# A change to a kernel

A Trainium2 kernel in raw Bass. Each change is traced through the code before it is run; then its result is given, and at the end why.

## The inputs

The reference program's inputs, by name, type and shape:

~~~text
x: float32 [2, 256, 128]
ctx_1024: float32 [2, 512, 128]
L0_attn_sink_bias: float32 []
L0_attn_Wq: float32 [128, 128]
L0_attn_bq: float32 [128]
L0_attn_Wk: float32 [32, 128]
L0_attn_bk: float32 [32]
L0_attn_Wv: float32 [32, 128]
L0_attn_bv: float32 [32]
L0_attn_Wo: float32 [128, 128]
L0_attn_bo: float32 [128]
L0_xattn_Wq: float32 [128, 128]
L0_xattn_Wk: float32 [128, 128]
L0_xattn_Wv: float32 [128, 128]
L0_xattn_Wo: float32 [128, 128]
L0_ffn_router_weight: float32 [8, 128]
L0_ffn_router_bias: float32 [8]
L0_ffn_gate_up_proj: float32 [8, 128, 512]
L0_ffn_gate_up_bias: float32 [8, 512]
L0_ffn_down_proj: float32 [8, 256, 128]
L0_ffn_down_bias: float32 [8, 128]
~~~

## The kernel

This version passes the check below. Parts that the changes do not touch are left out, as marked.

~~~python
import numpy as np
import concourse.bass as bass
from concourse import mybir
from contextlib import ExitStack
P = 128
B, S, D = 2, 256, 128
T = B * S
NT = T // P
SK = 512
NKT = SK // P
H1, KV, HD1, WIN = 8, 2, 16, 32
H2, HD2 = 16, 8
NE, FI = 8, 256
NC = FI // P
TERMS = 6
SLOTS = 8
NPARTS = 3
NPAIR = H2 // 2
QUADS = 4
UNITS = B * QUADS
STEPS = 4 * UNITS
LAG2 = 8
LAGV = 2
RING = 4
LAST = STEPS + LAG2 + LAGV + 1
NX = B * NE
AHEAD = 4
FFN_FROM = STEPS
EPS = 1e-5
ONES2 = float(np.uint32(0x3F803F80).view(np.float32))
MASKED = -1e30
STRIP = (P, P + WIN)
HB = (4, 3)
VC = 2 * HD1
Q_PARTS = (0, 0, 0, 1, 1, 2)
K_PARTS = (0, 1, 2, 0, 1, 0)
PACK1 = dict(ident=P, wq=P, wk=P, wv=P, bq=1, bk=1, sink=1, head=H1, wo=P, bv=P, bo=D)
PACK2 = dict(wq=P, wk=P, wv=P, wo=P, wr=NE, br=NE, gub=4 * NE, iota=NE)
def columns(pack):
    at, out = 0, {}
    for name, n in pack.items():
        out[name] = (at, at + n)
        at += n
    return out, at
def build(nc, x, ctxT, pack1, pack2, maskc, gu, dn, db, out):
    fp32, bf16, u32 = mybir.dt.float32, mybir.dt.bfloat16, mybir.dt.uint32
    ALU, ACT, AX = mybir.AluOpType, mybir.ActivationFunctionType, mybir.AxisListType
    c1, n1 = columns(PACK1)
    c2, n2 = columns(PACK2)
    with ExitStack() as ctx:
        def sb(name, shape, dt=fp32):
            return ctx.enter_context(nc.sbuf_tensor(name, shape, dt))
        def sem(name):
            return ctx.enter_context(nc.semaphore(name))
# ... lines 55 to 67 left out
        xnT = sb("xnT", [P, 3, T])
# ... lines 69 to 73 left out
        rmax1 = sb("rmax1", [P, NT, H1])
        sums1 = sb("sums1", [P, NT, H1])
        esink = sb("esink", [P, NT, H1])
        den1 = sb("den1", [P, NT, H1])
        rden1 = sb("rden1", [P, NT, H1])
        pT1 = sb("pT1", [P, 2, H1, P])
        pTs = sb("pTs", [WIN, H1, WIN])
        oT1 = sb("oT1", [P, 2, P])
        x1 = sb("x1", [P, NT, D])
        kparts = sb("kparts", [P, SLOTS, B * SK], bf16)
        qparts = sb("qparts", [P, SLOTS, T], bf16)
        kst = sb("kst", [P, NPAIR, B * SK], bf16)
        qst = sb("qst", [P, NPAIR, B, 2, S], bf16)
        vaug = sb("vaug", [P, B * NKT, H2, 32])
        m2 = sb("m2", [P, NT, H2])
        nmr = sb("nmr", [P, 2, 2, 2, 2])
        nmq = sb("nmq", [P, 2, 2, 2, HD2, 2], bf16)
        nmp = sb("nmp", [4 * HD2, 2, S], bf16)
        pT2 = sb("pT2", [P, RING, 4, S])
        kres = pT2[:, :, :, :].rearrange("p a b c -> p (a b c)")[:, 2 * H1 * STRIP[1]:2 * H1 * STRIP[1] + B * SK]
        pn1 = pT2[:, :, :, :].rearrange("p a b c -> p (a b c)")[:, 0:2 * H1 * STRIP[1]].rearrange("p (n h j) -> p n h j", n=2, h=H1)
        big = sb("big", [P, 14 * T])
        oq = sb("oq", [P, 2, S])
        rs2 = sb("rs2", [P, NT, H2])
        o2 = xs
        o2T = sb("o2T", [P, T])
        x2 = sb("x2", [P, NT, D])
        lg = sb("lg", [P, NT, NE])
        lmax = sb("lmax", [P, NT])
        ex = sb("ex", [P, NT, NE])
        esum = sb("esum", [P, NT])
# ... lines 105 to 122 left out
        gu_sb = wexp[:, 0:NE * 2 * FI].rearrange("p (e n) -> p e n", e=NE)
        dn_sb = wexp[:, NE * 2 * FI:].rearrange("p (e c d) -> p e c d", e=NE, c=NC)
        acc = xbo
        wcol = lambda name: w1[:, c1[name][0]:c1[name][1]]
        xcol = lambda name: w2[:, c2[name][0]:c2[name][1]]
        identf = wcol("ident")
        mask_at = (msk[:, 0:4 * P], msk[:, 4 * P:4 * P + 3 * STRIP[1]])
        identb = msk[:, 4 * P + 3 * STRIP[1]:]
        ps = ctx.enter_context(nc.psum_tensor("ps", [P, 8, 512], fp32))
        psb = lambda b: ps[:, b, :]
        d_x, d_w1, d_msk, d_ctx, d_w2, d_gu, d_dn = (sem(n) for n in
                                                     ("d_x", "d_w1", "d_msk", "d_ctx", "d_w2", "d_gu", "d_dn"))
        d_kst = [sem(f"d_kst{u}") for u in range(QUADS)]
        d_qst = [sem(f"d_qst{k}") for k in range(B * NPAIR)]
        d_nm = [sem(f"d_nm{u}") for u in range(UNITS)]
        d_out = sem("d_out")
        zeroed = sem("zeroed")
        ones_ready = sem("ones_ready")
        vzeroed = sem("vzeroed")
        chain = sem("chain")
        kmid_ready = sem("kmid_ready")
        var_ready, rstd_ready, xn_ready, xbo_ready = sem("var_ready"), sem("rstd_ready"), sem("xn_ready"), sem("xbo_ready")
        xnT_ps, xnT_ready = sem("xnT_ps"), sem("xnT_ready")
        kv2_ps = sem("kv2_ps")
        khi_ready, kres_ready, kparts_ready, vaug_ready = (sem("khi_ready"), sem("kres_ready"), sem("kparts_ready"), sem("vaug_ready"))
        qkv1_ps = sem("qkv1_ps")
        qT_ready, kT_ready, kexp_ready, vpad_ready = sem("qT_ready"), sem("kT_ready"), sem("kexp_ready"), sem("vpad_ready")
        s1_ps, negm1_ready, p1_ready, esink_ready, pn1_ready = (sem("s1_ps"), sem("negm1_ready"), sem("p1_ready"), sem("esink_ready"), sem("pn1_ready"))
        spill_ready = sem("spill_ready")
        pT1_ps, pT1a_ready, pT1b_ready = sem("pT1_ps"), sem("pT1a_ready"), sem("pT1b_ready")
        q2_ps, qhi_ready, qres_ready, qparts_ready = sem("q2_ps"), sem("qhi_ready"), sem("qres_ready"), sem("qparts_ready")
        s2_ps, m2_ready = sem("s2_ps"), sem("m2_ready")
        gu3_ready, th_ready, u3_ready, bup_ready = sem("gu3_ready"), sem("th_ready"), sem("u3_ready"), sem("bup_ready")
        nmq_ready = sem("nmq_ready")
        m7_full, m7_read = sem("m7_full"), sem("m7_read")
        st_ps, p2_ready = sem("st_ps"), sem("p2_ready")
        pv_step, oq_ready, oqT_ps, o2_ready = sem("pv_step"), sem("oq_ready"), sem("oqT_ps"), sem("o2_ready")
        lg_ps, lg_ready, ex_ready, cw_ready = sem("lg_ps"), sem("lg_ready"), sem("ex_ready"), sem("cw_ready")
        cwT_ps, cwT_ready, db_ps, acc_ready = sem("cwT_ps"), sem("cwT_ready"), sem("db_ps"), sem("acc_ready")
        g_ps, u_ps, g1_ready, sg_ready, u1_ready = sem("g_ps"), sem("u_ps"), sem("g1_ready"), sem("sg_ready"), sem("u1_ready")
        u2_ready, glu_ready, act_ready, dn_ps, dn_used = (sem("u2_ready"), sem("glu_ready"), sem("act_ready"), sem("dn_ps"), sem("dn_used"))
        block = ctx.enter_context(nc.Block())
        turned_at = lambda g: (g - LAG2 - LAGV - 4) // 4 if g >= LAG2 + LAGV + 4 and (g - LAG2 - LAGV) % 4 == 0 else None
        def uses_at(g):
            out = [("o1", 3), ("y1", 3)] if g == 3 else []
            if g % 4 == 0 and 4 <= g < STEPS + 4:
                out.append(("maxima", g // 4 - 1))
            if turned_at(g) is not None:
                out.append(("outputs", turned_at(g)))
            return out + [u for at, u in ((5, ("xn2", 1)), (6, ("q2", 1)), (27, ("o2T", 0)), (29, ("y2", 0)), (31, ("xn3", 0)),
                                          (33, ("router", 0)), (35, ("cwT", 0)), (37, ("bias", 0))) if at == g]
        chunk_at = {**{FFN_FROM + n: n for n in range(NC * AHEAD)}, **{41: 8, 43: 9}}
        CHUNKS_IN_STEPS = len(chunk_at)
        LATE = {10: ("o2T", 1), 11: ("y2", 1), 14: ("xn3", 1), 15: ("router", 1), 20: ("cwT", 1), 21: ("bias", 1)}
        Y2_CHUNK, ROUTER_CHUNK = (n for n in sorted(LATE) if LATE[n][0] in ("y2", "router"))
        USES = [("q1", 0), ("o1", 0), ("y1", 0), ("o1", 1), ("y1", 1), ("xn2", 0), ("q2", 0), ("o1", 2), ("y1", 2)] + [u for g in range(LAST + 1) for u in uses_at(g)] + [LATE[n] for n in sorted(LATE)]
        use = {u: k for k, u in enumerate(USES)}
        heads_of_bank = lambda k: [(i, min(i + HB[k], H1)) for i in range(0, H1, HB[k])]
        s1_bank = lambda t: (0, 2, 0, 4)[t]
        s2_bank = lambda g: 2 - 2 * (g % 2)
        M7 = 7
        unit = lambda u: (u // QUADS, u % QUADS)
        @block.sync
        def _(sp):
# ... lines 187 to 194 left out
            sp.wait_ge(kparts_ready, 4)
            sp.wait_ge(ones_ready, 1)
            for pair in range(NPAIR):
                sp.dma_start(kst[:, pair, :], kparts[2 * pair * HD2:2 * (pair + 1) * HD2, :, :]).then_inc(d_kst[pair // 2], 16)
            def stack_queries(b, pairs):
                sp.wait_ge(qparts_ready, 2 * (b + 1))
                sp.wait_ge(m7_read, use["q2", b] + 1)
                sp.wait_ge(ones_ready, 2)
                sp.wait_ge(zeroed, 4)
                for pair in pairs:
                    for s in range(2):
                        h = 2 * pair + s
                        sp.dma_start(qst[64 * s:64 * (s + 1), pair, b, s, :],
                                     qparts[h * HD2:(h + 1) * HD2, :, b * S:(b + 1) * S]).then_inc(d_qst[b * NPAIR + pair], 16)
            def stack_maxima(u):
                b, quad = unit(u)
                sp.wait_ge(m7_read, use["maxima", u] + 1)
                for s in range(2):
                    sp.dma_start(qst[64 * s + TERMS:64 * (s + 1):SLOTS, 2 * quad:2 * quad + 2, b, s, :],
                                 nmp[2 * HD2 * s:2 * HD2 * (s + 1), u % 2, :]).then_inc(d_nm[u], 16)
            stack_queries(0, range(NPAIR))
            stack_maxima(0)
            stack_maxima(1)
            stack_queries(1, range(0, 4))
            stack_maxima(2)
            stack_queries(1, range(4, NPAIR))
            for u in range(3, UNITS):
                stack_maxima(u)
            for b in range(B):
                sp.wait_ge(acc_ready, 2 * (b + 1))
                sp.dma_start(out[b * S:(b + 1) * S, :].rearrange("(t p) d -> p t d", p=P), acc[:, 2 * b:2 * b + 2, :]).then_inc(d_out, 16)
            sp.wait_ge(d_out, 16 * B)
        def gate_times_up(pool, n):
            pool.wait_ge(g1_ready, n + 1)
            pool.wait_ge(u3_ready, n + 1)
            if n >= 2:
                pool.wait_ge(act_ready, n - 1)
            nc.gpsimd.tensor_tensor(gu3[:, n % 2, :], g1[:, n % 2, :], u3[:, n % 2, :], ALU.mult).then_inc(gu3_ready, 1)
        @block.gpsimd
        def _(pool):
            nc.gpsimd.memset(mhalf[:, :], -0.5).then_inc(zeroed, 1)
            nc.gpsimd.memset(vaug[:, :, :, :], 0.0).then_inc(zeroed, 1)
            pool.wait_ge(var_ready, 1)
            pool.wait_ge(zeroed, 2)
            nc.gpsimd.tensor_tensor(rstd[:, 0, :], veps[:, 0, :], mhalf[:, :], ALU.pow).then_inc(rstd_ready, 1)
            nc.gpsimd.memset(vaug[:, :, :, HD2:HD2 + 1], 1.0).then_inc(zeroed, 1)
            nc.gpsimd.memset(kparts[:, TERMS:SLOTS, :].rearrange("p a b -> p (a b)").bitcast(fp32), ONES2).then_inc(ones_ready, 1)
            nc.gpsimd.memset(qparts[:, TERMS:SLOTS, :].rearrange("p a b -> p (a b)").bitcast(fp32), 0.0).then_inc(ones_ready, 1)
            nc.gpsimd.memset(nmq[:, :, :, :, :, :].rearrange("p a b c d e -> p (a b c d e)").bitcast(fp32), 0.0).then_inc(ones_ready, 1)
            nc.gpsimd.memset(qst[:, :, :, :, :].rearrange("p a b c d -> p (a b c d)").bitcast(fp32), 0.0).then_inc(zeroed, 1)
            pool.wait_ge(d_x, 16)
            pool.wait_ge(d_w1, 16)
            nc.gpsimd.tensor_tensor(xbo[:, :, :], xs[:, :, :], wcol("bo").unsqueeze(1).to_broadcast([P, NT, D]), ALU.add).then_inc(xbo_ready, 1)
            pool.wait_ge(kres_ready, 1)
            nc.gpsimd.tensor_copy(kparts[:, 1, :], kres[:, :]).then_inc(kmid_ready, 1)
            nc.gpsimd.tensor_copy(kparts[:, 4, :], kres[:, :]).then_inc(kparts_ready, 1)
            pool.wait_ge(kmid_ready, 1)
            nc.gpsimd.tensor_tensor(kparts[:, 2, :], kres[:, :], kparts[:, 1, :], ALU.subtract).then_inc(kparts_ready, 1)
            pool.wait_ge(d_w2, 16)
            nc.gpsimd.tensor_scalar(bup[:, :], xcol("gub"), 1.0, None, ALU.add).then_inc(bup_ready, 1)
            for k, (n, b) in enumerate(((1, 0), (1, 1), (2, 0), (2, 1))):
                if k == 3:
                    for chunk in range(Y2_CHUNK):
                        gate_times_up(pool, chunk)
                pool.wait_ge(var_ready, 2 + k)
                nc.gpsimd.tensor_tensor(rstd[:, n, 2 * b:2 * b + 2], veps[:, n, 2 * b:2 * b + 2], mhalf[:, 0:2], ALU.pow).then_inc(rstd_ready, 1)
            for n in range(Y2_CHUNK, NX * NC):
                gate_times_up(pool, n)
        @block.scalar
        def _(act):
            act.dma_start(ctx_sb[:, :], ctxT).then_inc(d_ctx, 16)
            act.dma_start(w2[:, :], pack2).then_inc(d_w2, 16)
            act.wait_ge(xnT_ps, 1)
            nc.scalar.activation(xnT[:, 0, :], psb(6), ACT.Copy).then_inc(xnT_ready, 1)
            act.wait_ge(qkv1_ps, 1)
            nc.scalar.activation(kT[:, :], psb(0), ACT.Identity, bias=wcol("bk")).then_inc(kT_ready, 1)
            def context_keys():
                act.wait_ge(kv2_ps, 1)
                for c in range(2):
                    nc.scalar.activation(kparts[:, 0, c * 512:(c + 1) * 512], psb(5 + c), ACT.Copy).then_inc(khi_ready, 1)
            def context_values():
                act.wait_ge(khi_ready, 2)
                for j, term in enumerate((3, 5)):
                    nc.scalar.activation(kparts[:, term, :], kparts[:, 0, :], ACT.Copy).then_inc(kparts_ready, 1)
                act.wait_ge(kv2_ps, 2)
                act.wait_ge(zeroed, 3)
                for c in range(2):
                    nc.scalar.activation(vaug[:, 4 * c:4 * c + 4, :, 0:HD2],
                                         psb(5 + c).rearrange("p (t h d) -> p t h d", t=4, d=HD2), ACT.Copy).then_inc(vaug_ready, 1)
            def softmax1(t):
                k = t % 2
                act.wait_ge(negm1_ready, t + 1)
                for i, (h0, h1) in enumerate(heads_of_bank(k)):
                    for h in range(h0, h1):
                        src = ps[:, s1_bank(t) + i, (h - h0) * STRIP[k]:(h - h0 + 1) * STRIP[k]]
                        if t >= 2 and h == 0:
                            act.wait_ge(pn1_ready, t - 1)
                        nc.scalar.activation(p1[:, k, h, 0:STRIP[k]], src, ACT.Exp, bias=negm1[:, t, h:h + 1],
                                             accum_out=sums1[:, t, h:h + 1]).then_inc(p1_ready, 1)
                nc.scalar.activation(esink[:, t, :], negm1[:, t, :], ACT.Exp, bias=wcol("sink")).then_inc(esink_ready, 1)
            def pT1_half(t):
                act.wait_ge(pT1_ps, t + 1)
                if t >= 2:
                    act.wait_ge(m7_full, use["o1", t - 2] + 1)
                nc.scalar.activation(pT1[:, t % 2, 0:4, :], psb(s1_bank(t)).rearrange("p (h q) -> p h q", h=4), ACT.Copy).then_inc(pT1a_ready, 1)
            def turn1(t):
                act.wait_ge(m7_full, use["o1", t] + 1)
                nc.scalar.activation(oT1[:, t % 2, :], ps[:, M7, 0:P], ACT.Copy).then_inc(m7_read, 1)
            def single(kind, b):
                k = use[kind, b]
                cols = slice(b * S, (b + 1) * S)
                if kind in ("xn2", "o2T", "xn3"):
                    dst = {"xn2": xnT[:, 1, cols], "o2T": o2T[:, cols], "xn3": xnT[:, 2, cols]}[kind]
                    act.wait_ge(m7_full, k + 1)
                    nc.scalar.activation(dst, ps[:, M7, 0:S], ACT.Copy).then_inc(m7_read, 1)
                if kind == "q2":
                    act.wait_ge(m7_full, k + 1)
                    nc.scalar.activation(qparts[:, 0:3, cols], ps[:, M7, 0:S].unsqueeze(1).to_broadcast([P, 3, S]), ACT.Copy).then_inc(qhi_ready, 1)
                if kind == "router":
                    act.wait_ge(lg_ready, b + 1)
                    nc.scalar.activation(ex[:, 2 * b:2 * b + 2, :], lg[:, 2 * b:2 * b + 2, :], ACT.Exp).then_inc(ex_ready, 1)
            softmax1(0)
# ... lines 317 to 328 left out
            turn1(2)
            def exponentials(g):
                if g >= RING:
                    act.wait_ge(pv_step, g - RING + 1)
                for pair in range(2):
                    n = 2 * g + pair
                    act.wait_ge(st_ps, n + 1)
                    nc.scalar.activation(pT2[:, g % RING, 2 * pair:2 * pair + 2, :],
                                         psb(4 + n % 2).rearrange("p (s q) -> p s q", s=2), ACT.Exp,
                                         scale=float(HD2) ** -0.5).then_inc(p2_ready, 1)
            def out_quad(u):
                act.wait_ge(pv_step, 4 * u + 4)
                if u >= 2:
                    act.wait_ge(m7_full, use["outputs", u - 2] + 1)
                nc.scalar.activation(oq[:, u % 2, :], ps[:, 6, 0:S], ACT.Copy).then_inc(oq_ready, 1)
            def expert_half(n):
                bias_u = bup[:, 4 * (n // NC % NE) + NC + n % NC:4 * (n // NC % NE) + NC + n % NC + 1]
                act.wait_ge(u_ps, n + 1)
                if n == 0:
                    act.wait_ge(bup_ready, 1)
                if n >= 2:
                    act.wait_ge(u3_ready, n - 1)
                nc.scalar.activation(u1[:, n % 2, :], ps[:, 2 + n % 2, 0:S], ACT.Identity, bias=bias_u).then_inc(u1_ready, 1)
                act.wait_ge(g1_ready, n + 1)
                if n >= 2:
                    act.wait_ge(act_ready, n - 1)
                nc.scalar.activation(th[:, n % 2, :], g1[:, n % 2, :], ACT.Tanh, scale=0.5 * 1.702).then_inc(th_ready, 1)
            for g in range(LAST + 1):
                if LAG2 <= g < STEPS + LAG2:
                    exponentials(g - LAG2)
                if g == 2:
                    pT1_half(3)
                if g == 3:
                    turn1(3)
                if g >= LAG2 + LAGV and (g - LAG2 - LAGV) % 4 == 3:
                    out_quad((g - LAG2 - LAGV) // 4)
                for kind, k in uses_at(g):
                    if kind not in ("maxima", "outputs", "o1", "y1"):
                        single(kind, k)
                if g in chunk_at:
                    expert_half(chunk_at[g])
            for n in range(CHUNKS_IN_STEPS, NX * NC):
                if n in LATE:
                    single(*LATE[n])
                expert_half(n)
        @block.vector
        def _(dve):
            links = [0]
            def link(ins):
                links[0] += 1
                ins.then_inc(chain, 1)
                dve.wait_ge(chain, links[0])
            def moments(n, src, tiles):
                for t in tiles:
                    links[0] += 1
                    nc.vector.bn_stats(stats[:, n, t, :], src[:, t, :]).then_inc(chain, 1)
                dve.wait_ge(chain, links[0])
                for t in tiles:
                    last = nc.vector.bn_aggr(mv[:, n, t, :], stats[:, n, t, :])
                link(last)
                tt = slice(tiles[0], tiles[-1] + 1)
                nc.vector.tensor_scalar(veps[:, n, tt], mv[:, n, tt, 1], EPS, None, ALU.add).then_inc(var_ready, 1)
            def normalise(n, src, tiles, k):
                dve.wait_ge(rstd_ready, k)
                for t in tiles:
                    nc.vector.tensor_scalar(xn[:, n, t, :], src[:, t, :], mv[:, n, t, 0:1], rstd[:, n, t:t + 1],
                                            ALU.subtract, ALU.mult).then_inc(xn_ready, 1)
            tiles_of = lambda b: range(2 * b, 2 * b + 2)
            nc.vector.memset(vpad[:, :, :, :], 0.0).then_inc(vzeroed, 1)
# ... lines 398 to 401 left out
            dve.wait_ge(d_w1, 16)
            dve.wait_ge(m7_full, use["q1", 0] + 1)
            nc.vector.tensor_scalar(qT[:, :], psb(M7), wcol("bq"), float(HD1) ** -0.5, ALU.add, ALU.mult).then_inc(m7_read, 1)
            dve.wait_ge(kT_ready, 1)
            def spread_keys(b):
                cols = slice(b * S, (b + 1) * S)
                for h in range(H1):
                    nc.vector.tensor_scalar(kexp[:, h, cols], kT[:, cols], w1[:, c1["head"][0] + h:c1["head"][0] + h + 1], None, ALU.mult).then_inc(kexp_ready, 1)
            by_pair = lambda v: v.rearrange("p h c -> p (h c)").rearrange("p (g k d) -> p g k d", k=4, d=HD1)[:, :, 0:4:3, :]
            rows = lambda v: v.rearrange("p (g r d) -> p g r d", r=2, d=HD1)
# ... lines 412 to 418 left out
            def context_keys():
                dve.wait_ge(khi_ready, 2)
                link(nc.vector.tensor_tensor(kres[:, 0:512], psb(5), kparts[:, 0, 0:512], ALU.subtract))
                nc.vector.tensor_tensor(kres[:, 512:1024], psb(6), kparts[:, 0, 512:1024], ALU.subtract).then_inc(kres_ready, 1)
            def maxima1(t):
                k = t % 2
                dve.wait_ge(s1_ps, t + 1)
                if k == 0:
                    link(nc.vector.tensor_reduce(rmax1[:, t, :], ps[:, s1_bank(t):s1_bank(t) + 2, :].rearrange("p b (h j) -> p (b h) j", h=4), AX.X, ALU.max))
                else:
                    a = s1_bank(t)
                    nc.vector.tensor_reduce(rmax1[:, t, 0:6].rearrange("p (b h) -> p b h", b=2),
                                            ps[:, a:a + 2, 0:3 * STRIP[1]].rearrange("p b (h j) -> p b h j", h=3), AX.X, ALU.max)
                    link(nc.vector.tensor_reduce(rmax1[:, t, 6:8], ps[:, a + 2, 0:2 * STRIP[1]].rearrange("p (h j) -> p h j", h=2), AX.X, ALU.max))
                nc.vector.tensor_scalar(negm1[:, t, :], rmax1[:, t, :], wcol("sink"), -1.0, ALU.max, ALU.mult).then_inc(negm1_ready, 1)
            def normalise_p(t):
                k = t % 2
# ... lines 436 to 441 left out
                nc.vector.tensor_tensor(pn1[:, k, :, 0:STRIP[k]], p1[:, k, :, 0:STRIP[k]],
                                        rden1[:, t, :].unsqueeze(2).to_broadcast([P, H1, STRIP[k]]), ALU.mult).then_inc(pn1_ready, 1)
                if k == 1:
                    dve.wait_ge(pn1_ready, t + 1)
                    if t == 3:
                        dve.wait_ge(m7_full, use["o1", 1] + 1)
                    nc.vector.transpose(pTs[:, :, :], pn1[0:WIN, 1, :, 0:WIN]).then_inc(spill_ready, 1)
            def pT1_half(t):
                dve.wait_ge(pT1_ps, t + 1)
                if t >= 2:
                    dve.wait_ge(m7_full, use["o1", t - 2] + 1)
                nc.vector.tensor_copy(pT1[:, t % 2, 4:8, :], psb(s1_bank(t) + 1).rearrange("p (h q) -> p h q", h=4)).then_inc(pT1b_ready, 1)
            def residual1(t):
                dve.wait_ge(m7_full, use["y1", t] + 1)
                dve.wait_ge(xbo_ready, 1)
                nc.vector.tensor_tensor(x1[:, t, :], ps[:, M7, P:2 * P], xbo[:, t, :], ALU.add).then_inc(m7_read, 1)
            def single(kind, b):
                k = use[kind, b]
                cols = slice(b * S, (b + 1) * S)
                tt = slice(2 * b, 2 * b + 2)
                if kind == "q2":
                    dve.wait_ge(qhi_ready, b + 1)
                    link(nc.vector.tensor_tensor(qres[:, cols], ps[:, M7, 0:S], qparts[:, 0, cols], ALU.subtract))
                    nc.vector.tensor_copy(qparts[:, 3, cols], qres[:, cols]).then_inc(qparts_ready, 1)
                    nc.vector.tensor_copy(qparts[:, 4, cols], qres[:, cols]).then_inc(qparts_ready, 1)
                    dve.wait_ge(qparts_ready, 2 * b + 1)
                    nc.vector.tensor_tensor(qparts[:, 5, cols], qres[:, cols], qparts[:, 3, cols], ALU.subtract).then_inc(m7_read, 1)
                if kind == "y2":
                    dve.wait_ge(m7_full, k + 1)
                    nc.vector.tensor_tensor(x2[:, tt, :], ps[:, M7, 0:S].rearrange("p (t d) -> p t d", t=2), x1[:, tt, :], ALU.add).then_inc(m7_read, 1)
                    dve.wait_ge(m7_read, k + 1)
                    moments(2, x2, tiles_of(b))
                if kind == "router":
                    dve.wait_ge(m7_full, k + 1)
                    br = xcol("br").unsqueeze(1).to_broadcast([P, 2, NE])
                    nc.vector.tensor_tensor(lg[:, tt, :], ps[:, M7, 0:2 * NE].rearrange("p (t e) -> p t e", e=NE), br, ALU.add).then_inc(m7_read, 1)
                    dve.wait_ge(m7_read, k + 1)
                    link(nc.vector.tensor_reduce(lmax[:, tt], lg[:, tt, :], AX.X, ALU.max))
                    nc.vector.tensor_tensor(lg[:, tt, :], lg[:, tt, :], lmax[:, tt].unsqueeze(2).to_broadcast([P, 2, NE]), ALU.subtract).then_inc(lg_ready, 1)
                if kind == "cwT":
                    dve.wait_ge(m7_full, k + 1)
                    nc.vector.tensor_copy(cwT[:, cols], ps[0:NE, M7, 0:S]).then_inc(m7_read, 1)
                if kind == "bias":
                    dve.wait_ge(m7_full, k + 1)
                    nc.vector.tensor_tensor(acc[:, tt, :], ps[:, M7, 0:S].rearrange("p (t d) -> p t d", t=2), x2[:, tt, :], ALU.add).then_inc(m7_read, 1)
            def top_two(b):
                tt = slice(2 * b, 2 * b + 2)
# ... lines 489 to 503 left out
                for k in range(2):
                    last = nc.vector.tensor_tensor(hw[:, k, tt, :], hit[:, k, tt, :], top[:, tt, k:k + 1].to_broadcast([P, 2, NE]), ALU.mult)
                link(last)
                nc.vector.tensor_tensor(cw[:, tt, :], hw[:, 0, tt, :], hw[:, 1, tt, :], ALU.add).then_inc(cw_ready, 1)
                dve.wait_ge(cw_ready, b + 1)
                link(nc.vector.tensor_scalar(cwh[:, tt, :], cw[:, tt, :], 0.5, None, ALU.mult))
            maxima1(0)
            spread_keys(1)
            maxima1(1)
            context_keys()
            normalise_p(0)
            pT1_half(0)
            normalise_p(1)
            residual1(0)
            pT1_half(1)
            residual1(1)
            dve.wait_ge(m7_read, use["y1", 1] + 1)
            moments(1, x1, tiles_of(0))
            normalise(1, x1, tiles_of(0), 2)
            maxima1(2)
            single("q2", 0)
            def split_max(u):
                b, quad = unit(u)
                m = m2[:, 2 * b:2 * b + 2, 4 * quad:4 * quad + 4].rearrange("p i (g s) -> p i s g", s=2)
                k = u % 2
                if u >= 2:
                    dve.wait_ge(m7_full, use["maxima", u - 2] + 1)
                else:
                    dve.wait_ge(ones_ready, 3)
                link(nc.vector.tensor_scalar(nmq[:, k, :, :, 0, :], m, -1.0, None, ALU.mult))
                for i in range(2):
                    last = nc.vector.scalar_tensor_tensor(nmr[:, k, i, :, :], m[:, i, :, :], -1.0, nmq[:, k, i, :, 0, :], ALU.mult, ALU.subtract)
                link(last)
                link(nc.vector.tensor_copy(nmq[:, k, :, :, 1, :], nmr[:, k, :, :, :]))
                nc.vector.tensor_tensor(nmq[:, k, :, :, 2, :], nmr[:, k, :, :, :], nmq[:, k, :, :, 1, :], ALU.subtract).then_inc(nmq_ready, 1)
            def max_rows(u):
                dve.wait_ge(m7_full, use["maxima", u] + 1)
                if u >= 2:
                    dve.wait_ge(d_nm[u - 2], 16 * 2)
                nc.vector.tensor_copy(nmp[:, u % 2, :], ps[0:4 * HD2, M7, 0:S]).then_inc(m7_read, 1)
            def head_outputs(u):
                b, quad = unit(u)
                dve.wait_ge(m7_full, use["outputs", u] + 1)
                o = ps[:, M7, 0:S].rearrange("p (i k c) -> p i k c", i=2, c=32)
                link(nc.vector.reciprocal(rs2[:, 2 * b:2 * b + 2, 4 * quad:4 * quad + 4], o[:, :, :, HD2]))
                nc.vector.tensor_tensor(o2[:, 2 * b:2 * b + 2, 32 * quad:32 * quad + 32].rearrange("p i (k d) -> p i k d", d=HD2),
                                        o[:, :, :, 0:HD2],
                                        rs2[:, 2 * b:2 * b + 2, 4 * quad:4 * quad + 4].unsqueeze(3).to_broadcast([P, 2, 4, HD2]),
                                        ALU.mult).then_inc(m7_read, 1)
            def expert_half(n):
                bias_g = w2[:, c2["gub"][0] + 4 * (n // NC % NE) + n % NC:c2["gub"][0] + 4 * (n // NC % NE) + n % NC + 1]
                dve.wait_ge(g_ps, n + 1)
                nc.vector.tensor_scalar(g1[:, n % 2, :], ps[:, n % 2, 0:S], bias_g, 7.0, ALU.add, ALU.min).then_inc(g1_ready, 1)
                dve.wait_ge(u1_ready, n + 1)
                nc.vector.tensor_scalar(u3[:, n % 2, :], u1[:, n % 2, :], -6.0, 8.0, ALU.max, ALU.min).then_inc(u3_ready, 1)
                if n >= 1:
                    activate(n - 1)
            def expert_chunk(n):
                expert_half(n)
                if n % NC == NC - 1 and n // NC >= AHEAD:
                    combine(n // NC - AHEAD)
            def activate(n):
                m, c = n // NC, n % NC
                dve.wait_ge(gu3_ready, n + 1)
                dve.wait_ge(th_ready, n + 1)
                if m >= AHEAD and c == 0:
                    dve.wait_ge(dn_ps, m - AHEAD + 1)
                nc.vector.scalar_tensor_tensor(act_sb[:, m % AHEAD, c, :], th[:, n % 2, :], 1.0, gu3[:, n % 2, :], ALU.add, ALU.mult).then_inc(act_ready, 1)
            def combine(m):
                b, e = m // NE, m % NE
                dve.wait_ge(dn_ps, m + 1)
                if e == 0:
                    dve.wait_ge(m7_read, use["bias", b] + 1)
                else:
                    dve.wait_ge(dn_used, 2 * (m - b))
                for t in tiles_of(b):
                    nc.vector.scalar_tensor_tensor(acc[:, t, :], ps[:, 4 + m % 2, (t % 2) * D:(t % 2 + 1) * D], cwh[:, t, e:e + 1], acc[:, t, :],
                                                   ALU.mult, ALU.add).then_inc(acc_ready if e == NE - 1 else dn_used, 1)
            def row_maxima(g):
                b, quad = unit(g // 4)
                qt, pair = 2 * b + g % 4 // 2, 2 * quad + g % 2
                dve.wait_ge(s2_ps, g + 1)
                nc.vector.tensor_reduce(m2[:, qt, 2 * pair:2 * pair + 2], ps[:, s2_bank(g):s2_bank(g) + 2, :], AX.X, ALU.max).then_inc(m2_ready, 1)
            maxima1(3)
            normalise_p(2)
            row_maxima(0)
            pT1_half(2)
            normalise_p(3)
            residual1(2)
            for g in range(LAST + 1):
                if g < STEPS:
                    if g >= 1:
                        row_maxima(g)
                    if g % 4 == 3:
                        dve.wait_ge(m2_ready, g + 1)
                        split_max(g // 4)
                if g == 2:
                    pT1_half(3)
                if g == 3:
                    residual1(3)
                    dve.wait_ge(m7_read, use["y1", 3] + 1)
                    moments(1, x1, tiles_of(1))
                if g == 4:
                    normalise(1, x1, tiles_of(1), 3)
                for kind, k in uses_at(g):
                    if kind == "maxima":
                        max_rows(k)
                    elif kind == "outputs":
                        head_outputs(k)
                    elif kind not in ("o1", "y1"):
                        single(kind, k)
                if g == 30:
                    normalise(2, x2, tiles_of(0), 4)
                if g == 34:
                    top_two(0)
                if g in chunk_at:
                    expert_chunk(chunk_at[g])
            for n in range(CHUNKS_IN_STEPS, NX * NC):
                if n in LATE:
                    single(*LATE[n])
                expert_chunk(n)
                if n == Y2_CHUNK:
                    normalise(2, x2, tiles_of(1), 5)
                if n == ROUTER_CHUNK:
                    top_two(1)
            activate(NX * NC - 1)
            for m in range(NX - AHEAD, NX):
                combine(m)
        @block.tensor
        def _(pe):
# ... lines 634 to 639 left out
            pe.wait_ge(xnT_ready, 1)
            mm(psb(M7), wcol("wq"), xnT[:, 0, :], start=True, stop=True).then_inc(m7_full, 1)
            mm(psb(0), wcol("wk"), xnT[:, 0, :], start=True, stop=True).then_inc(qkv1_ps, 1)
            for t in range(NT):
# ... lines 644 to 648 left out
            def context_keys():
                pe.wait_ge(d_ctx, 16)
                pe.wait_ge(d_w2, 16)
                pe.wait_ge(vpad_ready, B + NT)
                for c in range(2):
                    last = mm(psb(5 + c), xcol("wk"), ctx_sb[:, c * 512:(c + 1) * 512], start=True, stop=True)
                last.then_inc(kv2_ps, 1)
            def context_values():
                pe.wait_ge(kres_ready, 1)
                for k in range(B * NKT):
                    last = mm(ps[:, 5 + k // 4, (k % 4) * P:(k % 4 + 1) * P], ctx_sb[:, k * P:(k + 1) * P], xcol("wv"), start=True, stop=True)
                last.then_inc(kv2_ps, 1)
# ... lines 661 to 675 left out
            def strip_transposes(t):
                k, a = t % 2, s1_bank(t)
                pe.wait_ge(pn1_ready, t + 1)
                for h in range(H1):
                    last = nc.tensor.transpose(ps[:, a + h // 4, (h % 4) * P:(h % 4 + 1) * P], pn1[:, k, h, STRIP[k] - P:STRIP[k]], identf)
                last.then_inc(pT1_ps, 1)
            def strip_output(t):
                k = t % 2
                pe.wait_ge(pT1a_ready, t + 1)
                pe.wait_ge(pT1b_ready, t + 1)
                pe.wait_ge(m7_read, use["o1", t])
                if k == 1:
                    pe.wait_ge(spill_ready, t // 2 + 1)
# ... lines 689 to 692 left out
                if k == 1:
                    for odd in range(2):
                        for r in range(0, P, VC):
                            h = 2 * (r // VC) + odd
                            last = mm(ps[r:r + VC, M7, 0:WIN], vspill[:, t // 2, h, :], pTs[:, h, :], start=False, stop=bool(odd))
                last.then_inc(m7_full, 1)
                pe.wait_ge(m7_read, use["y1", t])
                mm(ps[:, M7, P:2 * P], oT1[:, k, :], wcol("wo"), start=True, stop=True).then_inc(m7_full, 1)
            def single(kind, b):
                k = use[kind, b]
                pe.wait_ge(m7_read, k)
                two = range(2)
                at = lambda j: ps[:, M7, j * P:(j + 1) * P]
                if kind == "xn2":
                    pe.wait_ge(xn_ready, NT + 2 * b + 2)
                    last = [nc.tensor.transpose(at(j), xn[:, 1, 2 * b + j, :], identf) for j in two][-1]
                if kind == "q2":
                    last = mm(ps[:, M7, 0:S], xcol("wq"), xnT[:, 1, b * S:(b + 1) * S], start=True, stop=True)
                if kind == "maxima":
                    pe.wait_ge(nmq_ready, b + 1)
                    last = [mm(ps[0:4 * HD2, M7, j * P:(j + 1) * P], nmq[:, b % 2, j, :, :, :].rearrange("p s j g -> p (s j g)"), identb,
                               start=True, stop=True) for j in two][-1]
                if kind == "outputs":
                    pe.wait_ge(oq_ready, b + 1)
                    last = [nc.tensor.transpose(at(j), oq[:, b % 2, j * P:(j + 1) * P], identf) for j in two][-1]
                if kind == "o2T":
                    last = [nc.tensor.transpose(at(j), o2[:, 2 * b + j, :], identf) for j in two][-1]
                if kind == "y2":
                    last = [mm(at(j), o2T[:, (2 * b + j) * P:(2 * b + j + 1) * P], xcol("wo"), start=True, stop=True) for j in two][-1]
                if kind == "xn3":
                    pe.wait_ge(xn_ready, 2 * NT + 2 * b + 2)
                    last = [nc.tensor.transpose(at(j), xn[:, 2, 2 * b + j, :], identf) for j in two][-1]
                if kind == "router":
                    last = [mm(ps[:, M7, j * NE:(j + 1) * NE], xnT[:, 2, (2 * b + j) * P:(2 * b + j + 1) * P], xcol("wr"), start=True, stop=True) for j in two][-1]
                if kind == "cwT":
                    pe.wait_ge(cw_ready, b + 1)
                    last = [nc.tensor.transpose(ps[0:NE, M7, j * P:(j + 1) * P], cw[:, 2 * b + j, :], identf) for j in two][-1]
                if kind == "bias":
                    pe.wait_ge(d_dn, 32)
                    last = [mm(at(j), cwT[:, (2 * b + j) * P:(2 * b + j + 1) * P], db_sb[:, :], start=True, stop=True) for j in two][-1]
                last.then_inc(m7_full, 1)
            pe.wait_ge(d_msk, 16)
            pe.wait_ge(m7_read, use["q1", 0] + 1)
            pe.wait_ge(kexp_ready, H1)
            strip_scores(0)
# ... lines 738 to 750 left out
            def row_scores(g):
                b, quad = unit(g // 4)
                qt, pair = g % 4 // 2, 2 * quad + g % 2
                if g % 4 == 0:
                    pe.wait_ge(d_kst[quad], 16 * 2)
                if g % 4 < 2:
                    pe.wait_ge(d_qst[b * NPAIR + pair], 16 * 2)
                if g >= 2:
                    pe.wait_ge(m2_ready, g - 1)
                else:
                    pe.wait_ge(pT1a_ready, 2 + g)
# ... lines 762 to 765 left out
            def key_scores(g):
                b, quad = unit(g // 4)
                k0 = b * SK + g % 4 * P
                for pair in range(2):
                    n = 2 * g + pair
                    if n >= 2:
                        pe.wait_ge(p2_ready, n - 1)
                    else:
                        pe.wait_ge(pT1a_ready, NT)
                        pe.wait_ge(pT1b_ready, NT)
                    mm(psb(4 + n % 2), kst[:, 2 * quad + pair, k0:k0 + P], qst[:, 2 * quad + pair, b, :, :],
                       start=True, stop=True).then_inc(st_ps, 1)
            def weighted_values(g):
                b, quad = unit(g // 4)
                step = g % 4
                if step == 0:
                    if g >= 4:
                        pe.wait_ge(oq_ready, g // 4)
                pe.wait_ge(p2_ready, 2 * g + 2)
                for k in range(4):
                    last = mm(ps[32 * k:32 * k + 32, 6, 0:S], vaug[:, b * NKT + step, 4 * quad + k, :], pT2[:, g % RING, k, :],
                              start=(step == 0), stop=(step == NKT - 1))
                last.then_inc(pv_step, 1)
            def up(n):
                m, c = n // NC, n % NC
                b, e = m // NE, m % NE
                if n >= 2:
                    pe.wait_ge(g1_ready, n - 1)
                else:
                    pe.wait_ge(m2_ready, STEPS)
                mm(ps[:, n % 2, 0:S], gu_sb[:, e, c * P:(c + 1) * P], xnT[:, 2, b * S:(b + 1) * S], start=True, stop=True).then_inc(g_ps, 1)
                if n >= 2:
                    pe.wait_ge(u1_ready, n - 1)
                mm(ps[:, 2 + n % 2, 0:S], gu_sb[:, e, FI + c * P:FI + (c + 1) * P], xnT[:, 2, b * S:(b + 1) * S], start=True, stop=True).then_inc(u_ps, 1)
            def down(m):
                b, e = m // NE, m % NE
                pe.wait_ge(act_ready, NC * (m + 1))
                if m < 2:
                    pe.wait_ge(d_dn, 32)
                    pe.wait_ge(p2_ready, 2 * STEPS)
                if m >= 2:
                    if (m - 2) % NE == NE - 1:
                        pe.wait_ge(acc_ready, 2 * ((m - 2) // NE + 1))
                    else:
                        pe.wait_ge(dn_used, 2 * (m - 1 - (m - 2) // NE))
                for j in range(2):
# ... lines 812 to 815 left out
            def chunk(n):
                if n % NC == 0 and n // NC >= AHEAD:
                    down(n // NC - AHEAD)
                up(n)
# ... lines 820 to 822 left out
            for g in range(LAST + 1):
# ... lines 824 to 829 left out
                if LAG2 <= g < STEPS + LAG2:
                    if (g - LAG2) % 4 == 0:
                        pe.wait_ge(d_nm[(g - LAG2) // 4], 16 * 2)
                    key_scores(g - LAG2)
                if LAG2 + LAGV <= g < STEPS + LAG2 + LAGV:
# ... lines 835 to 848 left out
def kernel(**inputs):
# ... lines 850 to 868 left out
    masks = [np.tile(np.where(ok, 0.0, MASKED), (1, n)) for ok, n in ((first, HB[0]), (second, HB[1]))]
# ... lines 870 to 876 left out
    args = [nc.dram_tensor(k, v.shape, mybir.dt.from_np(v.dtype), kind="ExternalInput").ap() for k, v in arrays.items()]
    out = nc.dram_tensor("out", (T, D), mybir.dt.float32, kind="ExternalOutput").ap()
# ... lines 879 to 882 left out
~~~

## The check

Each version is built for the chip and then run in the instruction-level simulator with its race detector on. The run must end, and the outputs must be finite and agree with the reference within bounds. A version can fail by a data race, a semaphore race, a deadlock, NaN or inf, wrong values, a read of memory that it has not written, or a refusal by the build. The simulator fills memory that was never written with NaN and refuses most reads of bytes that still belong to an earlier tile. The race detector takes semaphore waits and drains, with what follows from them, as order. Queue order serves between TensorE's matmuls and transposes, except in the row-tile case below; on another engine it does not order a compute instruction's write after an earlier compute instruction's read, whatever the distance. It also counts as data races, when nothing orders them, two engines on one PSUM bank and 32-partition quadrant, reads included; two matmuls from different row tiles of one tiling mode into one bank and quadrant; and two Pool instructions in which different Q7 cores both read or both write the same 16 partitions, the cores being counted from each operand's start partition. A wait on an engine's compute instruction covers its earlier compute instructions. Most reads of SBUF or PSUM bytes last written under another tensor's name are refused, padding included.

## Change 1, to the kernel above

~~~diff
--- before.py
+++ after.py
@@ -86,7 +86,8 @@
         qst = sb("qst", [P, NPAIR, B, 2, S], bf16)
         vaug = sb("vaug", [P, B * NKT, H2, 32])
         m2 = sb("m2", [P, NT, H2])
-        nmr = sb("nmr", [P, 2, 2, 2, 2])
+        nmf = sb("nmf", [P, 2, 2, 2])
+        nmr = sb("nmr", [P, 2, 2, 2])
         nmq = sb("nmq", [P, 2, 2, 2, HD2, 2], bf16)
         nmp = sb("nmp", [4 * HD2, 2, S], bf16)
         pT2 = sb("pT2", [P, RING, 4, S])
@@ -140,6 +141,7 @@
         ones_ready = sem("ones_ready")
         vzeroed = sem("vzeroed")
         chain = sem("chain")
+        pchain = sem("pchain")
         kmid_ready = sem("kmid_ready")
         var_ready, rstd_ready, xn_ready, xbo_ready = sem("var_ready"), sem("rstd_ready"), sem("xn_ready"), sem("xbo_ready")
         xnT_ps, xnT_ready = sem("xnT_ps"), sem("xnT_ready")
@@ -165,7 +167,7 @@
         turned_at = lambda g: (g - LAG2 - LAGV - 4) // 4 if g >= LAG2 + LAGV + 4 and (g - LAG2 - LAGV) % 4 == 0 else None
         def uses_at(g):
             out = [("o1", 3), ("y1", 3)] if g == 3 else []
-            if g % 4 == 0 and 4 <= g < STEPS + 4:
+            if g % 4 == 1 and 4 <= g < STEPS + 4:
                 out.append(("maxima", g // 4 - 1))
             if turned_at(g) is not None:
                 out.append(("outputs", turned_at(g)))
@@ -224,6 +226,24 @@
                 sp.wait_ge(acc_ready, 2 * (b + 1))
                 sp.dma_start(out[b * S:(b + 1) * S, :].rearrange("(t p) d -> p t d", p=P), acc[:, 2 * b:2 * b + 2, :]).then_inc(d_out, 16)
             sp.wait_ge(d_out, 16 * B)
+        def split_max(pool, u):
+            b, quad = unit(u)
+            m = m2[:, 2 * b:2 * b + 2, 4 * quad:4 * quad + 4].rearrange("p i (g s) -> p i s g", s=2)
+            k = u % 2
+            pool.wait_ge(m2_ready, 4 * (u + 1))
+            if u == 0:
+                pool.wait_ge(ones_ready, 3)
+            if u >= 2:
+                pool.wait_ge(m7_full, use["maxima", u - 2] + 1)
+            nc.gpsimd.tensor_scalar(nmf[:, :, :, :], m, -1.0, None, ALU.mult).then_inc(pchain, 1)
+            pool.wait_ge(pchain, 4 * u + 1)
+            nc.gpsimd.tensor_copy(nmq[:, k, :, :, 0, :], nmf[:, :, :, :]).then_inc(pchain, 1)
+            pool.wait_ge(pchain, 4 * u + 2)
+            nc.gpsimd.tensor_tensor(nmr[:, :, :, :], nmf[:, :, :, :], nmq[:, k, :, :, 0, :], ALU.subtract).then_inc(pchain, 1)
+            pool.wait_ge(pchain, 4 * u + 3)
+            nc.gpsimd.tensor_copy(nmq[:, k, :, :, 1, :], nmr[:, :, :, :]).then_inc(pchain, 1)
+            pool.wait_ge(pchain, 4 * u + 4)
+            nc.gpsimd.tensor_tensor(nmq[:, k, :, :, 2, :], nmr[:, :, :, :], nmq[:, k, :, :, 1, :], ALU.subtract).then_inc(nmq_ready, 1)
         def gate_times_up(pool, n):
             pool.wait_ge(g1_ready, n + 1)
             pool.wait_ge(u3_ready, n + 1)
@@ -253,7 +273,13 @@
             pool.wait_ge(d_w2, 16)
             nc.gpsimd.tensor_scalar(bup[:, :], xcol("gub"), 1.0, None, ALU.add).then_inc(bup_ready, 1)
             for k, (n, b) in enumerate(((1, 0), (1, 1), (2, 0), (2, 1))):
+                if k == 1:
+                    split_max(pool, 0)
+                if k == 2:
+                    for u in range(1, UNITS - 1):
+                        split_max(pool, u)
                 if k == 3:
+                    split_max(pool, UNITS - 1)
                     for chunk in range(Y2_CHUNK):
                         gate_times_up(pool, chunk)
                 pool.wait_ge(var_ready, 2 + k)
@@ -341,6 +367,11 @@
                 if u >= 2:
                     act.wait_ge(m7_full, use["outputs", u - 2] + 1)
                 nc.scalar.activation(oq[:, u % 2, :], ps[:, 6, 0:S], ACT.Copy).then_inc(oq_ready, 1)
+            def max_rows(u):
+                act.wait_ge(m7_full, use["maxima", u] + 1)
+                if u >= 2:
+                    act.wait_ge(d_nm[u - 2], 16 * 2)
+                nc.scalar.activation(nmp[:, u % 2, :], ps[0:4 * HD2, M7, 0:S], ACT.Copy).then_inc(m7_read, 1)
             def expert_half(n):
                 bias_u = bup[:, 4 * (n // NC % NE) + NC + n % NC:4 * (n // NC % NE) + NC + n % NC + 1]
                 act.wait_ge(u_ps, n + 1)
@@ -363,7 +394,9 @@
                 if g >= LAG2 + LAGV and (g - LAG2 - LAGV) % 4 == 3:
                     out_quad((g - LAG2 - LAGV) // 4)
                 for kind, k in uses_at(g):
-                    if kind not in ("maxima", "outputs", "o1", "y1"):
+                    if kind == "maxima":
+                        max_rows(k)
+                    elif kind not in ("outputs", "o1", "y1"):
                         single(kind, k)
                 if g in chunk_at:
                     expert_half(chunk_at[g])
@@ -522,25 +555,6 @@
             normalise(1, x1, tiles_of(0), 2)
             maxima1(2)
             single("q2", 0)
-            def split_max(u):
-                b, quad = unit(u)
-                m = m2[:, 2 * b:2 * b + 2, 4 * quad:4 * quad + 4].rearrange("p i (g s) -> p i s g", s=2)
-                k = u % 2
-                if u >= 2:
-                    dve.wait_ge(m7_full, use["maxima", u - 2] + 1)
-                else:
-                    dve.wait_ge(ones_ready, 3)
-                link(nc.vector.tensor_scalar(nmq[:, k, :, :, 0, :], m, -1.0, None, ALU.mult))
-                for i in range(2):
-                    last = nc.vector.scalar_tensor_tensor(nmr[:, k, i, :, :], m[:, i, :, :], -1.0, nmq[:, k, i, :, 0, :], ALU.mult, ALU.subtract)
-                link(last)
-                link(nc.vector.tensor_copy(nmq[:, k, :, :, 1, :], nmr[:, k, :, :, :]))
-                nc.vector.tensor_tensor(nmq[:, k, :, :, 2, :], nmr[:, k, :, :, :], nmq[:, k, :, :, 1, :], ALU.subtract).then_inc(nmq_ready, 1)
-            def max_rows(u):
-                dve.wait_ge(m7_full, use["maxima", u] + 1)
-                if u >= 2:
-                    dve.wait_ge(d_nm[u - 2], 16 * 2)
-                nc.vector.tensor_copy(nmp[:, u % 2, :], ps[0:4 * HD2, M7, 0:S]).then_inc(m7_read, 1)
             def head_outputs(u):
                 b, quad = unit(u)
                 dve.wait_ge(m7_full, use["outputs", u] + 1)
@@ -594,9 +608,6 @@
                 if g < STEPS:
                     if g >= 1:
                         row_maxima(g)
-                    if g % 4 == 3:
-                        dve.wait_ge(m2_ready, g + 1)
-                        split_max(g // 4)
                 if g == 2:
                     pT1_half(3)
                 if g == 3:
@@ -606,11 +617,9 @@
                 if g == 4:
                     normalise(1, x1, tiles_of(1), 3)
                 for kind, k in uses_at(g):
-                    if kind == "maxima":
-                        max_rows(k)
-                    elif kind == "outputs":
+                    if kind == "outputs":
                         head_outputs(k)
-                    elif kind not in ("o1", "y1"):
+                    elif kind not in ("o1", "y1", "maxima"):
                         single(kind, k)
                 if g == 30:
                     normalise(2, x2, tiles_of(0), 4)
~~~

### Trace

1. Hunks in order.
 - `nmr` shrinks from `[P,2,2,2,2]` to `[P,2,2,2]`, and `nmf` `[P,2,2,2]` is new. The bytes are the same: 64 per partition become 32+32.
 - New semaphore `pchain`.
 - `uses_at`: maxima move from `g % 4 == 0` to `g % 4 == 1`.
 - `split_max` moves from VectorE to Pool, with `pchain` waits.
 - The Pool rstd loop calls it: u=0 at k=1, u=1..6 at k=2, u=7 at k=3.
 - `max_rows` moves from VectorE to ScalarE (PSUM bank 7 to `nmp`).
 - The VectorE definitions and calls are removed.

2. Use numbering. STEPS=32, so the maxima steps are g=5, 9, ..., 33, giving u = g//4-1 = 0..7, eight units as before. `USES` and `use` are built from the same function, so the indices shift together. At g=5 the list is maxima 0, then xn2 1; at 29, maxima 6, then y2 0; at 33, maxima 7, then router 0. Outputs fall on g=14, 18, ..., 42, so there is no clash. The TensorE call site is in the left-out lines 835-848, and its order inside a step cannot be read. ScalarE and VectorE both walk `uses_at(g)`. Numbering is consistent in what is printed.

3. Does bank 7 keep one owner at a time? TensorE's `single` does `pe.wait_ge(m7_read, k)`, writes, then increments `m7_full`. ScalarE does `act.wait_ge(m7_full, use["maxima", u] + 1)`, reads `ps[0:32, M7, 0:S]` and increments `m7_read`. An earlier VectorE read reaches the ScalarE read through `m7_read`, TensorE and `m7_full`; a later VectorE read follows the same way. Increments of `m7_read` by two engines are therefore ordered by the alternation. No bank conflict and no mixed increments.

4. Operands on the new engines. All five Pool instructions use SBUF only, satisfying the Trainium skill's PSUM page, which bars GpSimd from PSUM. `m` is [P,2,2,2] after slicing and rearranging, as are `nmf`, `nmr` and `nmq[:, k, :, :, 0, :]`. Types are fp32 with a bf16 output or second input, which `kparts[:, 2, :]` on Pool already combines. ScalarE reads PSUM in fp32 and writes SBUF `nmp` in bf16; the values are already bf16 terms times an identity, so nothing is lost.

5. Values. The old code formed bf16(-m), then -m minus it. The new code stores -m in fp32 `nmf`, rounds to slot 0, subtracts into `nmr`, rounds to slot 1, and puts the remainder in slot 2. The three terms are the same. Slots 3..7 hold the zeros of the Pool memset of `nmq`, which `pool.wait_ge(ones_ready, 3)` covers at u=0. `nmf` and `nmr` are written before each read.

6. `pchain` counts. There are four increments per unit: u=0 waits 1, 2, 3, 4; u=3 waits 13..16; u=7 waits 29..32. Each instruction reading the previous result waits for it. Only Pool increments and waits, so each value has one meaning. The final subtract increments `nmq_ready`, 1..8, and TensorE waits `b + 1` with b carrying u.

7. Can `nmr` of unit u+1 overwrite what the final subtract of unit u still reads? Pool never waits on `nmq_ready`, and queue order does not order a write after a read. Before writing `nmr` for u+1, however, Pool waits `pchain >= 4(u+1)+1`, met by the `nmf` write of u+1, which follows that final subtract in the queue. A wait on an engine's compute instruction covers its earlier compute instructions, so the read is finished. What the `nmf` write itself can disturb are the two readers of the old `nmf`, the copy and the first subtract; `4u+2` and `4u+3` have been waited. All operands start at partition 0, so each Q7 core keeps its own partitions.

8. `nmq` double buffer. Unit 2 reuses k=0 after `pool.wait_ge(m7_full, use["maxima", 0] + 1)`, which TensorE raises after both matmuls reading it; unit 7 waits for unit 5. That TensorE read followed `nmq_ready`, so the older final write is ordered too.

9. `m2`. Pool waits `m2_ready >= 4(u+1)`: 4, 16 (u=3), 32 (u=7). VectorE increments once per `row_maxima(g)`, and each g writes its own columns, never rewritten. The removed VectorE self-wait guarded only `split_max`.

10. `nmp` and `qst`. ScalarE waits `d_nm[u-2] >= 32`, both DMAs of the slot's last user, before rewriting. SP's `stack_maxima(u)` waits for the `m7_read` that the ScalarE copy raises. Its write over rows of `qst` already read by `row_scores` is ordered through `s2_ps`, `m2_ready`, Pool, `nmq_ready`, TensorE, ScalarE and `m7_read`. The body of `row_scores` is partly left out, but its printed `d_qst` wait also orders the earlier query DMAs for that quad.

11. Does Pool's fixed order hang? k=0 needs `var_ready` 2, before the steps.
 - k=1: `split_max(0)` needs VectorE g=3; then rstd needs `var_ready` 3, also g=3. VectorE's `normalise` at g=4 waits `rstd_ready` 3, which Pool can supply; TensorE needs `nmq_ready` 1 only at g=5.
 - k=2: units 1..6 need `m2_ready` up to 28, g=27, and maxima up to unit 4, g=21. Then `var_ready` 4 comes from y2 0 at g=29, and `normalise` at g=30 waits `rstd_ready` 4.
 - k=3: unit 7 needs g=31 and maxima 5 at g=25, and precedes gate 0. VectorE first needs `gu3_ready` at g=33, in `activate(0)`.
 No cycle.

12. SP and key scores. Maxima u is copied at 4u+5, and TensorE waits `d_nm[u]` at 4u+8: 5 against 8, 17 against 20, 33 against 36. SP sends queries (1, pairs 0..3) after maxima 1 at g=9, needed at g=16; q2 1 is read at g=6. Pairs 4..7 go after maxima 2 at g=13, needed at g=24. ScalarE `max_rows(7)` waits `d_nm[5]`, sent after g=25. At g=9 ScalarE runs `exponentials(1)` first; its keys need only unit 0's maxima, ready earlier.

13. Did a removed VectorE wait protect something else? `head_outputs` writes `o2`, which is `xs`, read long before by `bn_stats`. Its own `link` on the reciprocal covers earlier VectorE reads. `moments` at g=3 waits `m7_read` for y1 3, covering the residual writes. Pool's reads of `kres`, inside `pT2`, reach ScalarE's exponentials through `kparts_ready`, SP, `d_kst` and TensorE. Aliases in lines 105-122 are left out and are not judged.

14. Weighing. No fault followed from any step. The riskiest new access is the single-buffered `nmr` write in `split_max(u+1)`, closed by `pool.wait_ge(pchain, 4 * u + 1)`, which covers the previous unit's last subtract; next is Pool's in-order queue, which step 11 clears. The forecast is that the version passes.

Verdict before the run: it passes the check (chance of passing: 88 in 100).

### Result

The version failed with a data race.

~~~text
RaceCondition: Single-core race (core 0)
READ(xnT) without proper synchronization with prior op WRITE(xnT) which is Activation instruction #120, but this READ is only synchronized with Activation instructions through #119.
Prior Instruction I-623 : ACT Activation wait:S[m7_full]>=28 out=[dt.float32@xnT_set+1024:[[1536, 128], [1, 256]]] in=[dt.float32@ps_set+3584:[[4096, 128], [1, 256]], 0, 1, 0] func=ActivationFunctionType.Copy  update:S[m7_read]++1
Current Instruction I-2121 :  PE Matmult wait:S[m2_ready]>=32 out=[dt.float32@ps_set:[[4096, 128], [1, 256]]] in=[dt.float32@xnT_set+1024:[[1536, 128], [1, 256]], dt.float32@wexp_set:[[6144, 128], [1, 128]]] start_tensor_calc=True stop_tensor_calc=True tile_size=(128, 128) tile_position=(0, 0)  update:S[g_ps]++1
~~~

## Trying a fix

The message names ScalarE's write of the third part of `xnT` for batch 0 and TensorE's `up(0)`, which reads it waiting only for `m2_ready` 32. In the new `USES`, `("xn3", 0)` has index 27, so its copy waits for `m7_full` 28 and raises `m7_read` to 28. Before the change, `maxima` 7 at g=32 had index 28, and its `pe.wait_ge(m7_read, k)` covered that copy, likely ahead of chunk 0 in the left-out step body. The new `g % 4 == 1` moves it to g=33, and chunk 0 stays at `FFN_FROM`, 32. TensorE has to wait for the copy before `up(0)`. The wait belongs beside the read, independent of where maxima stand. Batch 1 starts at chunk 16, after router 1 at chunk 15 has waited; `router` 0 waits for 29.

~~~diff
--- before.py
+++ after.py
@@ -803,4 +803,5 @@
                 else:
                     pe.wait_ge(m2_ready, STEPS)
+                    pe.wait_ge(m7_read, use["xn3", 0] + 1)
                 mm(ps[:, n % 2, 0:S], gu_sb[:, e, c * P:(c + 1) * P], xnT[:, 2, b * S:(b + 1) * S], start=True, stop=True).then_inc(g_ps, 1)
                 if n >= 2:
~~~

The added wait asks for `m7_read` 28, the count raised by the named copy, and is the same count that `maxima` 7 supplied at g=32 before. TensorE fills bank 7 for `xn3` 0 at g=31, so ScalarE can reach the copy without chunk 0 and no cycle appears. The next increment follows TensorE's own wait for 28, so the semaphore keeps its order. The remaining risk is an alias or order in left-out lines that this first fault hid. Chance of passing: 88 in 100.

The patched version passed the check.

The pass confirms that the missing order was the wait for the `xn3` copy; the patched version was not run on a chip. The patch cures the fault and keeps the whole change. The `else` branch also serves chunk 1, where the wait is already met. That router 1 waits before chunk 16, and that `xn3` 0 is filled at g=31, rest on left-out TensorE lines, which the try did not mark. The head of `chunk` would serve too.

## Why change 1 failed

The rule is that engines are ordered only by semaphores, as the Trainium skill's architecture page has it: a reader on one engine needs a wait that covers the writer on another. `up` had no such wait of its own for its first chunk. Before the change it was protected by a side effect of an unrelated bank-7 use issued ahead of it. That this use, `maxima` 7, came ahead of chunk 0 in step 32 is inferred from the earlier version's pass, since the TensorE step body is left out. A chip could be harmed too: the matmul may read unfinished `xnT`.

The trace in hindsight. Step 2 stopped short, though what it states holds. It noted that the maxima move to g=5, 9, ..., 33, checked numbering and clashes, and closed with "Numbering is consistent in what is printed". It treated the move as one of numbering alone. But the wait at the head of TensorE's `single` also proves that every earlier bank-7 reader has finished. Listing g=31 to 33 would have shown `xn3`, then no bank-7 use, and chunk 0 already at 32.

Step 13 asked what the removed VectorE waits protected and did not ask it of the displaced TensorE wait. No step visited `up`. Step 14's "No fault followed from any step" was therefore drawn from an incomplete list. The `pchain`, `nmq` and `nmp` arguments of steps 6 to 8 and 10 needed no repair in the patched version, which passed.

To carry over. When a change moves an operation together with the wait in front of it, such as a use of a shared PSUM bank, list what that wait ordered at its old place, and check that each consumer issued between the old and new places still has a wait covering its producer.
